# A change to a kernel

A Trainium2 kernel in Tile. Each change is traced through the code before it is run; then its result is given, and at the end why.

## The kernel

This version passes the check below. Parts that the changes do not touch are left out, as marked.

~~~python
import math
from contextlib import ExitStack
import concourse.bass as bass
import concourse.tile as tile
from concourse import bass_isa, mybir
from concourse._compat import with_exitstack
from concourse.masks import make_identity
F32 = mybir.dt.float32
BF16 = mybir.dt.bfloat16
I32 = mybir.dt.int32
AF = mybir.ActivationFunctionType
ALU = mybir.AluOpType
AX = mybir.AxisListType
ET = mybir.EngineType
PSUM = bass.MemoryType.PSUM
DRAM = bass.MemoryType.DRAM
P = 128
N = 3125
D = 256
NB = 25
NP = NB * P
LAST = N - (NB - 1) * P
BB = 5
E = 50000
EP, EC = 125, 400
NC = 391
NS = 416
G = 4
NE = 8
ES = 56
DX = D + 4
# ... lines 32 to 34 left out
LOW = -1e30
QS = NS // 4
RS = 16
NR = 40
# ... lines 39 to 46 left out
def bc(ap, shape):
    idx, full = [], []
    own = list(ap.shape)
    for n in shape:
        if n is None:
            idx.append(slice(None))
            full.append(own.pop(0))
        else:
            idx.append(None)
            full.append(n)
    assert not own
    return ap[tuple(idx)].to_broadcast(full)
class Net:
    def __init__(self, ctx, tc, a, out):
# ... lines 61 to 63 left out
        self.dram = ctx.enter_context(tc.tile_pool(name="dram", bufs=1, space=DRAM))
        self.ident = c.tile([P, P], F32, name="ident")
        make_identity(nc, self.ident)
        self.cols = c.tile([P, P], F32, name="cols")
        nc.gpsimd.iota(self.cols, pattern=[[1, P]], base=0, channel_multiplier=0,
                       allow_small_or_imprecise_dtypes=True)
        self.row = c.tile([P, 1], F32, name="row")
        nc.gpsimd.iota(self.row, pattern=[[0, 1]], base=0, channel_multiplier=1,
                       allow_small_or_imprecise_dtypes=True)
        self.before = c.tile([P, P], F32, name="before")
        nc.vector.tensor_scalar(self.before, self.cols, self.row, None, op0=ALU.is_lt)
        self.earlier = c.tile([P, P], F32, name="earlier")
        nc.vector.tensor_scalar(self.earlier, self.cols, self.row, None, op0=ALU.is_gt)
        self.real = c.tile([P, 1], F32, name="real")
        nc.vector.tensor_scalar(self.real, self.row, float(LAST), None, op0=ALU.is_lt)
        self.low = c.tile([P, NE, NE], F32, name="low")
        nc.gpsimd.iota(self.low, pattern=[[1, NE], [-1, NE]], base=0, channel_multiplier=0,
                       allow_small_or_imprecise_dtypes=True)
        nc.vector.tensor_scalar(self.low, self.low, 0.0, None, op0=ALU.is_gt)
        self.first = c.tile([P, NE], F32, name="first")
        nc.gpsimd.iota(self.first, pattern=[[NP, NE]], base=1, channel_multiplier=0,
                       allow_small_or_imprecise_dtypes=True)
        self.ones = c.tile([P, P], F32, name="ones")
# ... lines 87 to 94 left out
        nc.gpsimd.iota(self.goes, pattern=[[P, NB], [NP, 2]], base=0, channel_multiplier=1,
                       allow_small_or_imprecise_dtypes=True)
# ... lines 97 to 100 left out
    def pool(self, name, bufs, space=None, side=None):
        more = {} if space is None else dict(space=space)
        return self.tc.tile_pool(name=name, bufs=bufs, side=side, reuse_waits="tile", **more)
# ... lines 104 to 113 left out
    def rows(self, pool, name):
        w = self.a[name]
        n = w.shape[-1]
        t = pool.tile([P, n], F32, name=name + "_rows")
        self.nc.sync.dma_start(t, bass.AP(tensor=w.tensor, offset=w.offset, ap=[[0, P], [1, n]]))
        return t
    def edges(self):
        nc, tc, c = self.nc, self.tc, self.ec
        self.src = c.tile([P, NS], I32, name="src")
        self.dl = c.tile([P, NS], F32, name="dl")
        self.ew = c.tile([P, NS], F32, name="ew")
        self.blk = c.tile([1, NS], I32, name="blk")
        self.gathers = c.tile([1, 1], I32, name="gathers")
# ... lines 127 to 136 stand in the diff
            nc.sync.dma_start(dst, self.a["dst"])
            nxt = p.tile([EP, EC], I32, name="nxt")
# ... lines 139 to 142 left out
            srcs = p.tile([EP, EC], I32, name="srcs")
            nc.sync.dma_start(srcs, self.a["src"])
            ws = p.tile([EP, EC], F32, name="ws")
# ... lines 146 to 176 left out
        with self.pool("slot", 1, side="right") as p, self.pool("slot_ps", 1, PSUM) as ps:
            fl = p.tile([1, 2, NC], F32, name="fl")
# ... lines 179 to 225 left out
            for i in range(4):
                nc.gpsimd.indirect_dma_start(out=got[:, i, :], out_offset=None, in_=lv,
                                             in_offset=bass.IndirectOffsetOnAxis(ap=chunk[:, i:i + 1], axis=0))
            rows = p.tile([n, 3, 4, P], F32, name="rows")
# ... lines 230 to 248 left out
            for j, out in enumerate((self.src, self.dl, self.ew)):
                q = ps.tile([P, NS], F32, name="tr", bufs=2)
                for i in range(4):
                    nc.tensor.transpose(q[:, i * n:(i + 1) * n], rows[:, j, i, :], self.ident[:n, :n])
                nc.vector.tensor_copy(out, q)
            q = ps.tile([1, NS], F32, name="bt")
            for i in range(4):
                nc.tensor.matmul(q[:, i * n:(i + 1) * n], b[:, i:i + 1], self.ident[:n, :n], start=True, stop=True)
            nc.vector.tensor_copy(self.blk, q)
            self.runs(rows[:, 1], b)
# ... lines 259 to 265 stand in the diff
            nc.vector.tensor_scalar(after, dl, float(P), None, op0=ALU.is_ge)
            ends = p.tile([n, 2, 4], F32, name="ends")
            v = p.tile([n, 4, P], F32, name="v")
            nc.vector.scalar_tensor_tensor(v, before, 1000.0, dl, op0=ALU.mult, op1=ALU.add)
            nc.vector.tensor_reduce(ends[:, 0], v, axis=AX.X, op=ALU.min)
# ... lines 271 to 276 stand in the diff
            d = p.tile([n, 4, P], F32, name="d")
            nc.vector.memset(d[:, :, 0:1], 1.0)
            nc.vector.tensor_tensor(d[:, :, 1:], dl[:, :, 1:], dl[:, :, :P - 1], ALU.is_gt)
# ... lines 280 to 294 stand in the diff
            fl = p.tile([P, 2, NS], F32, name="fl2")
            for j in range(2):
                q = ps.tile([P, NS], F32, name="fl", bufs=2)
                for i in range(4):
                    nc.tensor.matmul(q[:, i * n:(i + 1) * n], wide[:, j, i, :], self.ident[:n, :n],
                                     start=True, stop=True)
                nc.scalar.copy(fl[:, j, :], q)
            first, last = fl[:NE, 0, :], fl[:NE, 1, :]
            nc.vector.memset(self.links, 1.0)
            nc.vector.tensor_tensor(self.links[:, 1, 1:], first[:, 1:], last[:, :NS - 1], ALU.not_equal)
# ... lines 305 to 335 stand in the diff
                self.pool("so_ps", 1, PSUM) as ps:
            di = p.tile([EP, EC], I32, name="di")
# ... lines 338 to 345 left out
            for b in range(nk):
                oh = p2.tile([EP, EC], F32, name="oh")
                nc.vector.tensor_scalar(oh, key, float(b), None, op0=ALU.is_equal, op1=ALU.add,
                                        accum_out=cnt[:, b:b + 1])
            after = p.tile([P, P], F32, name="after")
# ... lines 351 to 354 left out
            all_ = p.tile([P, nk], F32, name="all")
            nc.vector.tensor_copy(all_, q[:, 0, :])
            zero = p.tile([P, EC], F32, name="zero")
# ... lines 358 to 363 left out
            at = p.tile([EP, EC], F32, name="at")
            nc.vector.memset(at, 0.0)
            for b in range(nk):
                oh = p2.tile([EP, EC], F32, name="oh")
# ... lines 368 to 397 left out
        self.nc.scalar.activation(out, x, AF.Identity, bias=off[:, i:i + 1], scale=rs[:, i:i + 1])
# ... lines 399 to 406 left out
    def tok(self, q, xT, t, w, cols=slice(None), bias=None):
        nc, nk = self.nc, w.shape[1]
        if bias is not None:
            nc.tensor.matmul(q, self.ones3, bias, start=True, stop=False)
        for k in range(nk):
            nc.tensor.matmul(q, xT[:, k, t * P:(t + 1) * P], w[:, k, cols],
                             start=(k == 0 and bias is None), stop=(k == nk - 1))
    def three(self, row, out, left, parts, name):
        nc = self.nc
        for k in range(3):
            v = left if k else row
            nc.vector.tensor_copy(parts[:, k, :], v)
            if k < 2:
                nc.vector.tensor_tensor(left, v, parts[:, k, :], ALU.subtract)
        d = self.dram.tile(list(parts.shape), BF16, name=name)
        nc.sync.dma_start(d, parts)
        nc.sync.dma_start(out, d.rearrange("o k f -> (o k) f"))
        return out
# ... lines 425 to 436 left out
    def feat(self, q, xT, s, n, w, f0, more=()):
# ... lines 438 to 441 left out
    def norm_group(self, p, ps, b, keep_xn=False, each=None, turn=True):
# ... lines 443 to 457 left out
    def norm_x(self, ps=None, **how):
# ... lines 459 to 470 left out
    def one_hot(self, pool, g, cols=None, **more):
        oh = pool.tile([P, G, P], F32, name="oh", **more)
# ... lines 473 to 476 left out
        at = agg.rearrange("p t w -> p (t w)")[:, bass.ds(self.block_of(t, ET.DVE) * w, w)]
# ... lines 478 to 481 left out
    def gather_sum(self, pool, ps, table, w, agg, weighted=False, ahead=7, steps=None, cols=None):
# ... lines 483 to 485 left out
        for g in range(NS // G):
# ... lines 487 to 489 left out
                    m = pool.tile([P, n, w], F32, name="msg", bufs=ahead)
                self.gather(m[:, j % n, :], table, g * G + j)
                msg.append(m[:, j % n, :])
            if weighted and cols is not None:
                for j in range(G):
                    nc.scalar.mul(msg[j], msg[j], self.ew[:, g * G + j:g * G + j + 1])
                oh = self.one_hot(pool, g, cols, bufs=3)
            elif weighted:
                oh = pool.tile([P, G, P], F32, name="oh", bufs=3)
# ... lines 499 to 502 left out
            else:
                oh = self.one_hot(pool, g)
# ... lines 505 to 511 left out
    def sum_group(self, ps, oh, msg, w):
        n = 512 // w or 1
        out = []
        for j in range(G):
            if j % n == 0:
                q = ps.tile([P, 512], F32, name="g", bufs=4)
            r = q[:, (j % n) * w:(j % n + 1) * w]
# ... lines 519 to 525 stand in the diff
        M = nh * H
        lo, hi = ((self.lo_rows, self.hi_rows), (self.lo2_rows, self.hi2_rows))[kk - 1]
        rows = self.dram.tile([H, NS, P], F32, name=f"terms{H}")
        BG, LG = 1, 2
        tab = self.dram.tile([NP, H], F32, name=f"tab{H}")
        nc.sync.dma_start(tab.rearrange("(t p) h -> p t h", p=P), al)
        with self.pool("st", 1) as p, self.pool("st2", 2) as p2, \
# ... lines 533 to 546 left out
            dl = self.dl[:, 3 * QS:]
# ... lines 548 to 550 left out
            own = p.tile([P, 1], I32, name="own")
# ... lines 552 to 555 left out
            mine = p.tile([P, 1], F32, name="mine")
            nc.vector.tensor_copy(mine, own)
            head = p.tile([P, 1], F32, name="head")
# ... lines 559 to 572 left out
            def look_up(g):
                lw, hw = wide(lo, g, P, "lw"), wide(hi, g, M, "hw")
                oh = p2.tile([P, kk, G * P], BF16, name="ohl")
# ... lines 576 to 583 left out
            def select(g, hw, q):
                pr = p2.tile([P, G * P], F32, name="pr")
                picked = nc.vector.scalar_tensor_tensor(pr[:M], hw[:M], mine[:M], q[:M], op0=ALU.is_equal,
                                                        op1=ALU.mult)
                q3 = ps.tile([H, G * P], F32, name="q3")
                nc.tensor.matmul(q3, pick[:M], pr[:M], start=True, stop=True)
                if g % BG == 0:
                    self._out = p2.tile([H, BG * G * P], F32, name="outr")
                nc.scalar.copy(self._out[:, (g % BG) * G * P:(g % BG + 1) * G * P], q3)
                if g % BG == BG - 1:
# ... lines 594 to 600 stand in the diff
                part = ase[:, i * QS:(i + 1) * QS, :]
                if i < 3:
                    nc.sync.dma_start(v, rows[:, i * QS:(i + 1) * QS].rearrange("h t e -> t h e"))
                    nc.vector.tensor_tensor(v, v, bc(pen[:, i], [None, H, None]), ALU.add)
                else:
                    nc.vector.tensor_tensor(part, part, bc(far[:, 0], [None, None, H]), ALU.add)
                for h0 in range(0, H, 4):
                    q = ps.tile([P, 512], F32, name="tr")
                    for h in range(4):
                        if i < 3:
                            nc.tensor.transpose(q[:, h * QS:(h + 1) * QS], v[:, h0 + h, :], self.ident[:QS, :QS])
                        else:
                            nc.tensor.transpose(q[:QS, h * P:(h + 1) * P], part[:, :, h0 + h], self.ident)
                    if i < 3:
                        nc.scalar.copy(part[:, :, h0:h0 + 4], q[:, :4 * QS].rearrange("p (h t) -> p t h", h=4))
                    else:
# ... lines 617 to 625 stand in the diff
            for g in range(ng + 1):
                if g < ng:
# ... lines 628 to 630 left out
                done = g * G
                for i in range(2):
                    if (i + 1) * QS <= done - 3 * G < (i + 1) * QS + G:
                        scan(i)
                if g == (ng - 12 if H > 4 else ng):
                    with tc.issue_after(picked.ins):
# ... lines 637 to 709 stand in the diff
        state = {}
        heads = agg[:, :, :D].rearrange("p t (h c) -> p t h c", h=H)
        with ExitStack() as own:
            steps = side(own)
            msgs = own.enter_context(self.pool("msgs", 5))
            ps = own.enter_context(self.pool("gat_ps", 1, PSUM))
# ... lines 716 to 725 stand in the diff
                for j in range(n):
                    at = self.block_of(t0 + j, ET.Activation) * (6 * H)
                    nc.scalar.copy(rows[:, j, :], dmf[:, bass.ds(at, 6 * H)])
                state["pd", k] = pd, ohT, rows
            def look(k, i):
                pd, ohT, rows = state["pd", k]
                for j in range(i * G, (i + 1) * G):
                    nc.tensor.matmul(pd[:, j].rearrange("p s h k -> p (s h k)"), ohT[:, j, :], rows[:, j, :],
                                     start=True, stop=True)
            def weights(k):
                t0, n = k * Z * G, Z * G
# ... lines 737 to 746 stand in the diff
            def fetch(g):
                msg = msgs.tile([P, G, W], F32, name="msg")
                for j in range(G):
                    self.gather(msg[:, j, :D], htab, g * G + j)
                state["msg", g] = msg
            def scale(g):
                msg = state["msg", g]
# ... lines 754 to 762 stand in the diff
                out = []
                for j in range(G):
                    q = ps.tile([P, 512], F32, name="g", bufs=2)[:, :W]
                    nc.tensor.matmul(q, oh[:, j, :], msg[:, j, :], start=True, stop=True)
# ... lines 767 to 770 left out
            look(0, 1)
            weights(0)
# ... lines 773 to 783 stand in the diff
                    k = g // Z
                    if g % Z == 0:
# ... lines 786 to 796 left out
                    next(steps, None)
                if g < ng and during is not None:
# ... lines 799 to 824 stand in the diff
            for i in range(BB):
                nc.scalar.activation(o[:, i, :], o[:, i, :], AF.Identity, bias=off[:, i:i + 1], scale=rs[:, i:i + 1])
            between()
            nc.vector.tensor_tensor(o, o, bc(gamma, [None, BB, None]), ALU.mult)
            between()
            nc.vector.tensor_tensor(self.x[:, s], self.x[:, s], o, ALU.add)
            between()
            if then is not None:
# ... lines 833 to 845 left out
        nc.vector.tensor_reduce(m, v, axis=AX.X, op=ALU.add)
# ... lines 847 to 857 left out
    def through(self, pool, ps, wT, bd, w, own=False):
# ... lines 859 to 874 left out
    def key_values(self, mw, mp, ps, w, bias, gb, hc, bd, nb=BB):
# ... lines 876 to 886 left out
        zero = mw.tile([1, D], F32, name="zero")
# ... lines 888 to 929 left out
        nc.vector.tensor_scalar(nbv, bv, float(N), None, op0=ALU.mult)
# ... lines 931 to 945 left out
        mp = own.enter_context(self.pool("mix2", 2))
        mz = own.enter_context(self.pool("mix1", 1))
        ps = own.enter_context(self.pool("mix_ps", 2, PSUM))
        pre = "L0_mix_"
        w = self.weight(mw, pre + "w_qkv")
        bias = self.row_of_three(mw, pre + "b_kv")
# ... lines 952 to 988 left out
        pre = "L1_mix_"
# ... lines 990 to 1030 left out
    def mix2(self, mw, own):
        nc, tc = self.nc, self.tc
        mp = own.enter_context(self.pool("mix2", 2))
        mz = own.enter_context(self.pool("mix1", 1))
        ps = own.enter_context(self.pool("mix_ps", 2, PSUM))
        pre = "L2_mix_"
        w, wo = self.weight(mw, pre + "W_qkv"), self.weight(mw, pre + "W_out")
        bias, bq, bv = self.row_of_three(mw, pre + "b_qkv"), self.plain(mw, pre + "b_q"), self.plain(mw, pre + "b_v")
        fr = mw.tile([P, NB, 2], F32, name="fr")
        def steps():
            self.add_rows(mz, "L2_gnn_beta", pre + "b_out")
            self.centre(mz, w[:, :, :512], D)
            self.centre(mz, bias[0:1, None, :512], D)
            q = ps.tile([P, 512], F32, name="mm")
            for k in range(2):
# ... lines 1046 to 1059 stand in the diff
            for t in range(NB):
                n = LAST if t == NB - 1 else P
                q = ps.tile([P, 512], F32, name="mm")
                self.tok(q, self.xT, t, w, slice(0, 512), bias=bias3[:, :512])
                qk = mp.tile([P, 2, D], F32, name="qk")
                s2 = mp.tile([P, 2], F32, name="s2")
                for s in range(2):
                    nc.scalar.activation(qk[:, s, :], q[:, s * D:(s + 1) * D], AF.Square, accum_out=s2[:, s:s + 1])
# ... lines 1068 to 1111 left out
            for k in range(2):
# ... lines 1113 to 1115 left out
                nc.scalar.copy(vo[:, k, :], q)
            q = ps.tile([P, 512], F32, name="mm")[0:1, :D]
            for j in range(2):
                nc.tensor.matmul(q, bv[:, j:j + 1], wo[:, j, :], start=(j == 0), stop=(j == 1))
# ... lines 1120 to 1129 stand in the diff
                    nc.scalar.activation(q2[:, k, :n], q, AF.Square, bias=bq[:, k:k + 1])
                yield
                for i in range(n // P):
                    t = s // P + i
                    q = ps.tile([P, 512], F32, name="mm")
                    self.tok(q[:, :D], q2, i, ko)
                    self.tok(q[:, D:], self.xT, t, vo, bias=bo3)
# ... lines 1137 to 1141 left out
    def mix3(self, mw, own, ps):
        tc = self.tc
        mp = own.enter_context(self.pool("mix2", 2))
        mz = own.enter_context(self.pool("mix1", 1))
        pre = "L3_mix_"
# ... lines 1147 to 1166 left out
        parts = pool.tile([P, 3, f], BF16, name="sp3")
# ... lines 1168 to 1174 left out
    def mixture(self, whole, mark, pre, names, kind, gate, gate_b, H, act, twice=False, affine=None):
# ... lines 1176 to 1188 left out
        def begin(own, ps=None):
# ... lines 1190 to 1249 left out
            at = r.tile([P, BB, 2], F32, name="at")
            last = r.tile([P, BB], F32, name="last")
            nc.vector.tensor_reduce(last, pos, axis=AX.X, op=ALU.max)
            both = r.tile([P, BB], F32, name="both")
# ... lines 1254 to 1287 left out
                zero = p.tile([P, NE], F32, name="zero")
# ... lines 1289 to 1309 left out
                q = few.tile([P, ES], F32, name="own")
                nc.tensor.matmul(q, self.ones[0:1, :], place, start=True, stop=True)
                own, void = (p.tile([P, ES], F32, name=n) for n in ("own", "void"))
# ... lines 1313 to 1411 left out
        nc.vector.tensor_reduce(m, lg, axis=AX.X, op=ALU.max)
# ... lines 1413 to 1419 left out
        nc.vector.tensor_reduce(s, e, axis=AX.X, op=ALU.add)
        if guard:
            none = pool.tile([P, nb], F32, name="none")
# ... lines 1423 to 1428 left out
        other, own = bc(v, [None, None, n, None]), bc(v, [None, None, None, n])
# ... lines 1430 to 1436 left out
        nc.vector.tensor_reduce(sel, gt, axis=AX.X, op=ALU.add)
# ... lines 1438 to 1451 left out
                zeros = pool.tile([P, DX], F32, name="zeros")
# ... lines 1453 to 1480 left out
        pre = f"L1_gnn_c{i}_"
        w1, w2 = self.weight(pool, pre + "w1"), self.weight(pool, pre + "w2")
        b1, b2 = self.three_of(pool, pre + "b1"), self.plain(pool, pre + "b2")
        g, be = self.plain(pool, pre + "g"), self.plain(pool, pre + "b")
        tab = self.dram.tile([NP, D], F32, name=pre + "tab")
        agg = pool.tile([P, NB, D], F32, name="agg")
# ... lines 1487 to 1533 left out
            self.rooms = c.tile([P, NR, 2 * NB], BF16, name="rooms")
# ... lines 1535 to 1592 left out
        for t0, n in units:
# ... lines 1594 to 1621 left out
        pre = "L2_ffn_"
        p = whole.enter_context(self.pool("kept", 1, side="right"))
        lp = whole.enter_context(self.pool("kept2", 2, side="right"))
        ps = whole.enter_context(self.pool("kept_ps", 4, PSUM))
# ... lines 1626 to 1656 left out
                junk = lp.tile([P, D], F32, name="junk")
# ... lines 1658 to 1679 left out
                base = r.tile([P, 1], I32, name="base")
# ... lines 1681 to 1712 left out
                both = r.tile([P, 2, NB], F32, name="both")
# ... lines 1714 to 1750 left out
        junk = p.tile([P, NS], F32, name="junk")
# ... lines 1752 to 1754 left out
        nc.vector.tensor_scalar(diag, self.ident, col, None, op0=ALU.mult)
# ... lines 1756 to 1766 left out
        zero = p.tile([P, NB], F32, name="zero")
# ... lines 1768 to 1778 left out
        nc.vector.tensor_reduce(blk, le, axis=AX.X, op=ALU.add)
        for of, to in ((start, s), (first[:, :NB], f), (first[:, 1:], e)):
# ... lines 1781 to 1783 left out
        nc.vector.scalar_tensor_tensor(s, s, float(RS), f, op0=ALU.mult, op1=ALU.add)
        nc.vector.tensor_tensor(slots, e, s, ALU.subtract)
        nc.vector.tensor_scalar(s, s, float(NS), None, op0=ALU.min)
# ... lines 1787 to 1794 left out
        W = NR * RS
        n = RB * RS
        M = NB * n
        at, slots = (p.tile(s, t, name=x) for s, t, x in (([1, NR], I32, "at"), ([P, NR], F32, "slots")))
        ident, ones, less = (p.tile([P, P], BF16, name=x) for x in ("identb", "onesb", "lessb"))
# ... lines 1800 to 1876 left out
    def counts(self, p, ps, cols):
# ... lines 1878 to 1890 left out
        for u in range(NR):
            T = p.tile([P, NB, P], BF16, name="T", bufs=2)
# ... lines 1893 to 1935 left out
            def three(v, *to):
                for k, t in enumerate(to):
                    nc.scalar.copy(t, v)
                    if k < 2:
                        nc.vector.tensor_tensor(v, v, t, ALU.subtract)
# ... lines 1941 to 2117 left out
    def layer3(self):
        nc, tc = self.nc, self.tc
        with ExitStack() as whole:
            begin, route, rest = self.mixture(whole, 2, "L3_ffn_", ("W1", "b1", "W2", "b2"), "again", "L3_ffn_Wr",
# ... lines 2122 to 2131 left out
            with cmp.Else():
                self.dense3(begin, route)
            yield
            rest()
    def store(self):
        nc = self.nc
        o = self.out
# ... lines 2139 to 2145 stand in the diff
        self.long, self.short, self.names = long, short, names
    def tile(self, shape, dtype, name, **more):
        long = name in self.names or name.startswith("L")
        return (self.long if long else self.short).tile(shape, dtype, name=name, **more)
@with_exitstack
def tile_gps(ctx: ExitStack, tc: tile.TileContext, a: dict, out: bass.AP):
    net = Net(ctx, tc, a, out)
    net.deg = net.c.tile([P, NB], F32, name="deg")
    with net.pool("edges", 1) as net.ec:
        with net.pool("xT", 1) as net.xp:
            net.xT = net.xp.tile([P, 2, NP], F32, name="xT")
            last = net.layer3()
# ... lines 2158 to 2222 left out
~~~

## The check

Each version is built for the chip and then run in the instruction-level simulator with its race detector on. The run must end, and the outputs must be finite and agree with the reference within bounds. A version can fail by a data race, a semaphore race, a deadlock, NaN or inf, wrong values, a read of memory that it has not written, or a refusal by the build. The simulator fills memory that was never written with NaN and refuses most reads of bytes that still belong to an earlier tile. Tile gives a tile its slot at its first write; tiles of one tag take their slots in the order in which the code first writes them, while other ready work may be reordered; a deadlock over slots is found when the kernel is built. The race detector takes semaphore waits and drains, with what follows from them, as order. Queue order serves between TensorE's matmuls and transposes, except in the row-tile case below; on another engine it does not order a compute instruction's write after an earlier compute instruction's read, whatever the distance. It also counts as data races, when nothing orders them, two engines on one PSUM bank and 32-partition quadrant, reads included; two matmuls from different row tiles of one tiling mode into one bank and quadrant; and two Pool instructions in which different Q7 cores both read or both write the same 16 partitions, the cores being counted from each operand's start partition. A wait on an engine's compute instruction covers its earlier compute instructions. Most reads of SBUF or PSUM bytes last written under another tensor's name are refused, padding included.

## Change 1, to the kernel above

~~~diff
--- before.py
+++ after.py
@@ -127,10 +127,10 @@
         self.counted = self.dram.tile([NP, NB * P], BF16, name="counted")
         self.dl_rows, self.lo_rows, self.hi_rows, self.lo2_rows, self.hi2_rows = (
             self.dram.tile([NS, P], BF16, name=n) for n in ("dl_rows", "lo_rows", "hi_rows", "lo2_rows", "hi2_rows"))
-        self.marks = self.rc.tile([QS, 3, 4, P], F32, name="marks")
+        self.marks = self.rc.tile([QS, 2, 4, P], F32, name="marks")
+        self.sides = self.rc.tile([QS, 2, 4, P], BF16, name="sides")
         self.links = self.rc.tile([NE, 2, NS], F32, name="links")
-        self.last = self.rc.tile([P, NB], I32, name="last")
-        self.none = self.rc.tile([P, NB], F32, name="none")
+        self.islast = self.rc.tile([P, NS], BF16, name="islast")
         listed = self.dram.tile([NC * P, 4], F32, name="listed")
         with self.pool("edge", 1, side="right") as p:
             dst = p.tile([EP, EC], I32, name="dst")
@@ -259,7 +259,8 @@
     def runs(self, dl, b):
         nc, tc, n = self.nc, self.tc, QS
         with self.pool("run", 1, side="right") as p, self.pool("run_ps", 1, PSUM) as ps:
-            reset, pen, later = (self.marks[:, i] for i in range(3))
+            reset, pen = (self.marks[:, i] for i in range(2))
+            later, earlier = (self.sides[:, i] for i in range(2))
             before = p.tile([n, 4, P], F32, name="before")
             nc.vector.tensor_scalar(before, dl, 0.0, None, op0=ALU.is_lt)
             after = p.tile([n, 4, P], F32, name="after")
@@ -271,6 +272,8 @@
             nc.vector.tensor_tensor(later, v, bc(ends[:, 0], [None, None, P]), ALU.is_gt)
             nc.vector.scalar_tensor_tensor(v, after, -1000.0, dl, op0=ALU.mult, op1=ALU.add)
             nc.vector.tensor_reduce(ends[:, 1], v, axis=AX.X, op=ALU.max)
+            nc.vector.tensor_tensor(earlier, v, bc(ends[:, 1], [None, None, P]), ALU.is_lt)
+            nc.vector.tensor_scalar(earlier, earlier, LOW, None, op0=ALU.mult)
             nc.vector.tensor_tensor(before, before, after, ALU.add)
             nc.vector.tensor_scalar(pen, before, LOW, None, op0=ALU.mult)
             nc.vector.tensor_scalar(later, later, LOW, None, op0=ALU.mult)
@@ -280,15 +283,8 @@
             nc.vector.tensor_tensor(v, d, before, ALU.is_gt)
             nc.vector.memset(v[:, :, 0:1], 1.0)
             nc.vector.tensor_scalar(reset, v, LOW, None, op0=ALU.mult)
-            g = p.tile([n, 4, P], F32, name="g")
             b128 = p.tile([n, 4], F32, name="b128")
             nc.vector.tensor_scalar(b128, b, float(P), None, op0=ALU.mult)
-            nc.vector.tensor_tensor(g, dl, bc(b128, [None, None, P]), ALU.add)
-            nc.vector.tensor_scalar(before, before, 1.0, -1e6, op0=ALU.min, op1=ALU.mult)
-            nc.vector.tensor_tensor(g, g, before, ALU.add)
-            nc.vector.tensor_scalar(g, g, -1.0, None, op0=ALU.max)
-            table = self.dram.tile([NS, P], F32, name="nodes")
-            nc.sync.dma_start(table.rearrange("(k t) e -> t k e", k=4), g)
             nc.vector.tensor_tensor(ends, ends, bc(b128, [None, 2, None]), ALU.add)
             wide = p.tile([n, 2, 4, P], F32, name="wide")
             nc.vector.tensor_copy(wide, bc(ends, [None, None, None, P]))
@@ -305,31 +301,20 @@
             nc.vector.tensor_tensor(self.links[:, 0, 1:], first[:, 1:], last[:, 1:], ALU.not_equal)
             nc.vector.tensor_tensor(self.links[:, 0, :], self.links[:, 0, :], self.links[:, 1, :], ALU.max)
             nc.vector.tensor_scalar(self.links, self.links, LOW, None, op0=ALU.mult)
-            node = p.tile([P, NB], F32, name="node")
-            nc.gpsimd.iota(node, pattern=[[P, NB]], base=0, channel_multiplier=1, allow_small_or_imprecise_dtypes=True)
-            k = p.tile([P, NB], F32, name="k")
-            for t in range(NB):
-                junk = p.tile([P, NS], F32, name="junk", bufs=2)
-                nc.vector.tensor_scalar(junk, fl[:, 0, :], node[:, t:t + 1], None, op0=ALU.is_le, op1=ALU.add,
-                                        accum_out=k[:, t:t + 1])
-            nc.vector.tensor_scalar(k, k, -1.0, 0.0, op0=ALU.add, op1=ALU.max)
-            ki = p.tile([P, NB], I32, name="ki")
-            nc.vector.tensor_copy(ki, k)
-            at = p.tile([P, NB, P], F32, name="at")
-            for t in range(NB):
-                nc.gpsimd.indirect_dma_start(out=at[:, t, :], out_offset=None, in_=table,
-                                             in_offset=bass.IndirectOffsetOnAxis(ap=ki[:, t:t + 1], axis=0))
-            places = p.tile([P, P], F32, name="places")
-            nc.vector.tensor_scalar(places, self.cols, 1.0, None, op0=ALU.add)
-            for t in range(NB):
-                nc.vector.scalar_tensor_tensor(at[:, t, :], at[:, t, :], node[:, t:t + 1], places,
-                                               op0=ALU.is_equal, op1=ALU.mult)
-            e = p.tile([P, NB], F32, name="e")
-            nc.vector.tensor_reduce(e, at, axis=AX.X, op=ALU.max)
-            nc.vector.tensor_scalar(self.none, e, 0.0, LOW, op0=ALU.is_equal, op1=ALU.mult)
-            nc.vector.tensor_scalar(e, e, -1.0, 0.0, op0=ALU.add, op1=ALU.max)
-            nc.vector.scalar_tensor_tensor(e, k, float(P), e, op0=ALU.mult, op1=ALU.add)
-            nc.vector.tensor_copy(self.last, e)
+            ends_here = p.tile([1, NS], F32, name="ends_here")
+            nc.vector.memset(ends_here[:, NS - 1:], 1.0)
+            nc.vector.tensor_scalar(ends_here[:, :NS - 1], self.links[0:1, 1, 1:], 0.0, None, op0=ALU.is_lt)
+            q = ps.tile([n, 4], F32, name="eh")
+            for i in range(4):
+                nc.tensor.matmul(q[:, i:i + 1], ends_here[:, i * n:(i + 1) * n], self.ones[0:1, 0:1],
+                                 start=True, stop=True)
+            nc.vector.tensor_copy(v[:, :, :P - 1], d[:, :, 1:])
+            nc.vector.tensor_copy(v[:, :, P - 1], q)
+            nc.vector.tensor_tensor(v, v, before, ALU.is_gt)
+            q = ps.tile([P, NS], F32, name="fl", bufs=2)
+            for i in range(4):
+                nc.tensor.transpose(q[:, i * n:(i + 1) * n], v[:, i, :], self.ident[:n, :n])
+            nc.vector.tensor_copy(self.islast, q)
     def sort_by(self, rec, nk, what, to):
         nc, tc = self.nc, self.tc
         with self.pool("so", 1) as p, self.pool("so2", 2) as p2, \
@@ -519,7 +504,7 @@
             self.summed = self.nc.tensor.matmul(r, oh[:, j, :], msg[j], start=True, stop=True)
             out.append(r)
         return out
-    def source_terms(self, pool, al, H, ase, segm):
+    def source_terms(self, pool, al, H, ase, mxe):
         nc, tc = self.nc, self.tc
         kk = 2 if H > 4 else 1
         nh = (NB + kk - 1) // kk
@@ -594,7 +579,13 @@
                     s, n = g // BG * BG * G, (g % BG + 1) * G
                     nc.sync.dma_start(rows[:, s:s + n].rearrange("h t e -> h (t e)"), self._out[:, :n * P])
                 return picked
-            reset, pen, later = (self.marks[:, i] for i in range(3))
+            reset, pen = (self.marks[:, i] for i in range(2))
+            later, earlier = (self.sides[:, i] for i in range(2))
+            behind = self.marks.rearrange("t i j e -> t (i j e)")
+            between = p.tile([H, NS], F32, name="between")
+            nc.vector.memset(between[:, NS - 1:], LOW)
+            nc.vector.tensor_tensor(between[:, :NS - 1], self.links[:H, 0, :NS - 1], self.links[:H, 1, 1:], ALU.add)
+            begs = p.tile([H, NS], F32, name="begs")
             vals, ends = {}, p.tile([H, NS], F32, name="ends")
             def scan(i):
                 v = p.tile([QS, H, P], F32, name=f"v{i}")
@@ -617,9 +608,15 @@
                         nc.scalar.copy(v[:, h0:h0 + 4, :], q[:QS].rearrange("t (h e) -> t h e", h=4))
                 for h in range(H):
                     nc.vector.tensor_tensor_scan(v[:, h, :], reset[:, i], v[:, h, :], LOW, ALU.add, ALU.max)
-                q = ps.tile([H, QS], F32, name="ce", bufs=1)
-                nc.tensor.transpose(q, v[:, :, P - 1], self.ident[:QS, :QS])
-                nc.vector.tensor_copy(ends[:, i * QS:(i + 1) * QS], q)
+                for h in range(H):
+                    at = i * P + 1
+                    nc.vector.tensor_tensor_scan(v[:, h, ::-1], behind[:, at:at + P][:, ::-1], v[:, h, ::-1], LOW,
+                                                 ALU.add, ALU.max)
+                q = ps.tile([H, 2, QS], F32, name="ce", bufs=1)
+                nc.tensor.transpose(q[:, 0], v[:, :, P - 1], self.ident[:QS, :QS])
+                nc.tensor.transpose(q[:, 1], v[:, :, 0], self.ident[:QS, :QS])
+                nc.vector.tensor_copy(ends[:, i * QS:(i + 1) * QS], q[:, 0])
+                nc.vector.tensor_copy(begs[:, i * QS:(i + 1) * QS], q[:, 1])
                 vals[i] = v
             held = {}
             ng = 3 * QS // G
@@ -637,73 +634,73 @@
                         scan(3)
             scan(2)
             nc.vector.tensor_tensor_scan(ends, self.links[:H, 0, :], ends, LOW, ALU.add, ALU.max)
-            over = p.tile([H, NS], F32, name="over")
-            nc.vector.memset(over[:, 0:1], LOW)
-            nc.vector.tensor_tensor(over[:, 1:], ends[:, :NS - 1], self.links[:H, 1, 1:], ALU.add)
-            q = ps.tile([QS, 4, H], F32, name="ov", bufs=1)
+            nc.vector.tensor_tensor_scan(begs[:, ::-1], between[:, ::-1], begs[:, ::-1], LOW, ALU.add, ALU.max)
+            over = p.tile([H, 2, NS], F32, name="over")
+            nc.vector.memset(over[:, 0, 0:1], LOW)
+            nc.vector.memset(over[:, 1, NS - 1:], LOW)
+            nc.vector.tensor_tensor(over[:, 0, 1:], ends[:, :NS - 1], self.links[:H, 1, 1:], ALU.add)
+            nc.vector.tensor_tensor(over[:, 1, :NS - 1], begs[:, 1:], self.links[:H, 1, 1:], ALU.add)
+            q = ps.tile([QS, 4, 2, H], F32, name="ov", bufs=1)
             for i in range(4):
-                nc.tensor.transpose(q[:, i, :], over[:, i * QS:(i + 1) * QS], self.ident[:H, :H])
-            ov = p.tile([QS, 4, H], F32, name="ovs")
+                for j in range(2):
+                    nc.tensor.transpose(q[:, i, j, :], over[:, j, i * QS:(i + 1) * QS], self.ident[:H, :H])
+            ov = p.tile([QS, 4, 2, H], F32, name="ovs")
             nc.vector.tensor_copy(ov, q)
             for i in range(4):
-                r = p.tile([QS, P, H], F32, name="r", bufs=8 // H)
-                for h in range(H):
-                    nc.vector.scalar_tensor_tensor(r[:, :, h], later[:, i], ov[:, i, h:h + 1], vals[i][:, h, :],
-                                                   op0=ALU.add, op1=ALU.max)
-                nc.sync.dma_start(segm[i * QS * P:(i + 1) * QS * P].rearrange("(t e) h -> t (e h)", e=P),
-                                  r.rearrange("t e h -> t (e h)"))
+                v = vals[i]
+                for h0 in range(0, H, 4):
+                    q = ps.tile([P, 512], F32, name="tr")
+                    for h in range(h0, h0 + 4):
+                        for j, mark in enumerate((later, earlier)):
+                            nc.vector.scalar_tensor_tensor(v[:, h, :], mark[:, i], ov[:, i, j, h:h + 1], v[:, h, :],
+                                                           op0=ALU.add, op1=ALU.max)
+                        nc.tensor.transpose(q[:, (h - h0) * QS:(h - h0 + 1) * QS], v[:, h, :], self.ident[:QS, :QS])
+                    nc.scalar.copy(mxe[:, i * QS:(i + 1) * QS, h0:h0 + 4],
+                                   q[:, :4 * QS].rearrange("p (h t) -> p t h", h=4))
     def gat(self, pool, pre, H, tiny, side, deg=None, after=None, during=None):
         nc, tc = self.nc, self.tc
         C = D // H
-        W = D + H + (deg is not None)
+        W = D + 2 * H + 1
         wd = self.a[pre + "W"]
+        htab = self.dram.tile([NP, D], F32, name=pre + "htab")
+        agg = pool.tile([P, NB, W], F32, name="agg")
+        al = pool.tile([P, 2, NB, H], F32, name="al")
+        both = pool.tile([P, NS, 2, H], F32, name="ase")
+        begin = ExitStack()
+        pool, whole = begin.enter_context(self.pool("head", 1)), pool
         w = pool.tile([P, 2, D + 2 * H], F32, name=pre + "W")
         nc.sync.dma_start(w[:, :, :D], wd.rearrange("(k p) f -> p k f", p=P))
         att = [self.rows(pool, pre + "att_src"), self.rows(pool, pre + "att_dst")]
-        bias, gamma = self.rows(pool, pre + "bias"), self.rows(pool, pre + "gamma")
+        bias = pool.tile([1, D + 2 * H], F32, name="bias")
+        nc.vector.memset(bias[:, D:], 0.0)
+        nc.sync.dma_start(bias[:, :D], self.a[pre + "bias"])
         for s in range(2):
             pr = pool.tile([P, 2, D], F32, name="pr", bufs=1)
             nc.vector.tensor_tensor(pr, w[:, :, :D], bc(att[s], [None, 2, None]), ALU.mult)
             nc.vector.tensor_reduce(w[:, :, D + s * H:D + (s + 1) * H], pr.rearrange("p t (h c) -> p t h c", h=H),
                                     axis=AX.X, op=ALU.add)
-        htab = self.dram.tile([NP, D], F32, name=pre + "htab")
-        segm = self.dram.tile([NS * P, H], F32, name=pre + "segm")
-        agg = pool.tile([P, NB, W], F32, name="agg")
-        al = pool.tile([P, 2, NB, H], F32, name="al")
-        ase = pool.tile([P, NS, H], F32, name="ase")
         with self.pool("gat_ps", 3, PSUM) as ps:
             for b in range(0, NB, BB):
                 for t in range(b, b + BB):
                     q = ps.tile([P, 512], F32, name="mm")[:, :D + 2 * H]
-                    self.tok(q, self.xT, t, w)
+                    nc.tensor.matmul(q, self.ones[0:1, :P], bias, start=True, stop=False)
+                    for k in range(2):
+                        nc.tensor.matmul(q, self.xT[:, k, t * P:(t + 1) * P], w[:, k, :], start=False, stop=(k == 1))
                     nc.scalar.copy(agg[:, t, :D], q[:, :D])
                     nc.vector.tensor_copy(al[:, :, t, :], q[:, D:].rearrange("p (s h) -> p s h", s=2))
                 nc.sync.dma_start(htab[b * P:(b + BB) * P].rearrange("(t p) f -> p t f", p=P), agg[:, b:b + BB, :D])
-        self.source_terms(pool, al[:, 0], H, ase, segm)
-        mx = pool.tile([P, NB, H], F32, name="mx")
-        for t in range(NB):
-            nc.gpsimd.indirect_dma_start(out=mx[:, t, :], out_offset=None, in_=segm,
-                                         in_offset=bass.IndirectOffsetOnAxis(ap=self.last[:, t:t + 1], axis=0))
-        nc.vector.tensor_tensor(mx, mx, bc(self.none, [None, None, H]), ALU.add)
-        nc.vector.tensor_tensor(mx, mx, al[:, 0], ALU.max)
+                nc.gpsimd.memset(agg[:, b:b + BB, :], 0.0)
+        begin.close()
+        pool = whole
         dm3 = pool.tile([P, NB, 2, H, 3], BF16, name="dm3")
-        ws = pool.tile([P, NB, H], F32, name="ws")
-        once = ExitStack()
-        op = once.enter_context(self.pool("once", 1))
-        dm = op.tile([P, NB, 2, H], F32, name="dm")
-        nc.vector.tensor_copy(dm[:, :, 0, :], al[:, 1])
-        nc.vector.tensor_tensor(mx, mx, al[:, 1], ALU.add)
-        nc.vector.scalar_tensor_tensor(dm[:, :, 1, :], mx, 0.2, mx, op0=ALU.mult, op1=ALU.max)
-        left = op.tile([P, NB, 2, H], F32, name="left")
-        for i in range(3):
-            v = left if i else dm
-            nc.vector.tensor_copy(dm3[..., i], v)
-            if i < 2:
-                nc.vector.tensor_tensor(left, v, dm3[..., i], ALU.subtract)
-        nc.vector.tensor_tensor(ws, al[:, 0], al[:, 1], ALU.add)
-        nc.vector.scalar_tensor_tensor(ws, ws, 0.2, ws, op0=ALU.mult, op1=ALU.max)
-        nc.vector.tensor_tensor(ws, ws, dm[:, :, 1, :], ALU.subtract)
-        once.close()
+        with self.pool("once", 1) as op:
+            left = op.tile([P, NB, 2, H], F32, name="left")
+            nc.vector.tensor_copy(left, al.rearrange("p s t h -> p t s h"))
+            for i in range(3):
+                nc.vector.tensor_copy(dm3[..., i], left)
+                if i < 2:
+                    nc.vector.tensor_tensor(left, left, dm3[..., i], ALU.subtract)
+        self.source_terms(pool, al[:, 0], H, both[:, :, 0, :], both[:, :, 1, :])
         dmf = dm3.rearrange("p t s h k -> p (t s h k)")
         Z = 2
         ng = NS // G
@@ -716,10 +713,10 @@
             pds = [ps.tile([P, Z * G, 2, H, 3], F32, name=f"pd{i}") for i in range(2)]
             def terms(k):
                 t0, n = k * Z * G, Z * G
-                dr = pool.tile([P, n, P], BF16, name="dr")
+                dr = pool.tile([P, n, P], BF16, name="dr", bufs=1)
                 rows = self.dl_rows[t0:t0 + n]
                 nc.sync.dma_start(dr, bass.AP(tensor=rows.tensor, offset=rows.offset, ap=[[0, P], [P, n], [1, P]]))
-                ohT = pool.tile([P, n, P], BF16, name="ohT")
+                ohT = pool.tile([P, n, P], BF16, name="ohT", bufs=1)
                 nc.vector.tensor_scalar(ohT, dr, self.row, None, op0=ALU.is_equal)
                 pd = pds[k % 2]
                 rows = pool.tile([P, n, 6 * H], BF16, name="stage")
@@ -737,10 +734,13 @@
                 pd4 = state.pop(("pd", k))[0]
                 pd = pool.tile([P, n, 2, H], F32, name="pds")
                 nc.vector.tensor_reduce(pd, pd4, axis=AX.X, op=ALU.add)
+                mine = both[:, t0:t0 + n]
+                nc.vector.tensor_tensor(mine[:, :, 1, :], mine[:, :, 1, :], pd[:, :, 0, :], ALU.max)
+                zs = pool.tile([P, n, 2, H], F32, name="zs")
+                nc.vector.tensor_tensor(zs, mine, bc(pd[:, :, 1, :], [None, None, 2, None]), ALU.add)
+                nc.vector.scalar_tensor_tensor(zs, zs, 0.2, zs, op0=ALU.mult, op1=ALU.max)
                 z = pool.tile([P, n, H], F32, name="z")
-                nc.vector.tensor_tensor(z, ase[:, t0:t0 + n, :], pd[:, :, 0, :], ALU.add)
-                nc.vector.scalar_tensor_tensor(z, z, 0.2, z, op0=ALU.mult, op1=ALU.max)
-                nc.vector.tensor_tensor(z, z, pd[:, :, 1, :], ALU.subtract)
+                nc.vector.tensor_tensor(z, zs[:, :, 0, :], zs[:, :, 1, :], ALU.subtract)
                 al_ = pool.tile([P, n, H], F32, name="alpha")
                 nc.scalar.activation(al_, z, AF.Exp)
                 state["w", k] = al_
@@ -754,9 +754,10 @@
                 al_ = state["w", g // Z][:, (g % Z) * G:(g % Z + 1) * G, :]
                 mh = msg[:, :, :D].rearrange("p j (h c) -> p j h c", h=H)
                 nc.vector.tensor_tensor(mh, mh, bc(al_, [None, None, None, C]), ALU.mult)
-                nc.vector.tensor_copy(msg[:, :, D:D + H], al_)
-                if deg is not None:
-                    nc.vector.memset(msg[:, :, D + H:], 1.0)
+                nc.scalar.copy(msg[:, :, D:D + H], al_)
+                nc.vector.tensor_tensor(msg[:, :, D + H:D + 2 * H], both[:, g * G:(g + 1) * G, 1, :],
+                                        bc(self.islast[:, g * G:(g + 1) * G], [None, None, H]), ALU.mult)
+                nc.vector.memset(msg[:, :, D + 2 * H:], 1.0)
                 state["oh", g] = self.one_hot(pool, g)
             def sums(g):
                 oh, msg = state.pop(("oh", g)), state.pop(("msg", g))
@@ -773,11 +774,6 @@
             terms(1)
             look(1, 0)
             look(1, 1)
-            nc.scalar.activation(ws, ws, AF.Exp)
-            nc.vector.tensor_tensor(heads, heads, bc(ws, [None, None, None, C]), ALU.mult)
-            nc.vector.tensor_copy(agg[:, :, D:D + H], ws)
-            if deg is not None:
-                nc.vector.memset(agg[:, :, D + H:], 0.0)
             for g in range(ng + 1):
                 if g < ng:
                     fetch(g)
@@ -799,26 +795,55 @@
                     during(g)
             for _ in steps:
                 pass
+        room = both.rearrange("p t s h -> p (t s h)")
+        slots = 4 if H > 4 else 2
+        own = room[:, :slots * BB * D].rearrange("p (k t f) -> p k t f", k=slots, f=D)
+        at = slots * BB * D
+        m, part, ws = (room[:, at + i * NB * H:at + (i + 1) * NB * H].rearrange("p (t h) -> p t h", h=H)
+                       for i in range(3))
+        at += 3 * NB * H
+        gamma, none = room[:, at:at + D], room[:, at + D:at + D + NB]
+        g = self.a[pre + "gamma"]
+        nc.sync.dma_start(gamma, bass.AP(tensor=g.tensor, offset=g.offset, ap=[[0, P], [1, D]]))
         if deg is not None:
-            nc.vector.tensor_copy(deg, agg[:, :, D + H])
+            nc.vector.tensor_copy(deg, agg[:, :, D + 2 * H])
+        nc.vector.tensor_scalar(none, agg[:, :, D + 2 * H], 1.0, -1.0, op0=ALU.min, op1=ALU.add)
+        nc.vector.tensor_tensor(m, al[:, 0], bc(none, [None, None, H]), ALU.mult)
+        nc.vector.tensor_tensor(m, agg[:, :, D + H:D + 2 * H], m, ALU.subtract)
+        nc.vector.tensor_tensor(m, m, al[:, 1], ALU.add)
+        nc.vector.scalar_tensor_tensor(m, m, 0.2, m, op0=ALU.mult, op1=ALU.max)
+        nc.vector.tensor_tensor(ws, al[:, 0], al[:, 1], ALU.add)
+        nc.vector.scalar_tensor_tensor(ws, ws, 0.2, ws, op0=ALU.mult, op1=ALU.max)
+        nc.vector.tensor_tensor(ws, ws, m, ALU.subtract)
+        nc.scalar.activation(ws, ws, AF.Exp)
         if tiny:
-            nc.vector.tensor_scalar(ws, agg[:, :, D:D + H], tiny, None, op0=ALU.add)
-            nc.vector.reciprocal(ws, ws)
+            nc.vector.scalar_tensor_tensor(part, agg[:, :, D:D + H], tiny, ws, op0=ALU.add, op1=ALU.add)
         else:
-            nc.vector.reciprocal(ws, agg[:, :, D:D + H])
+            nc.vector.tensor_tensor(part, agg[:, :, D:D + H], ws, ALU.add)
+        nc.vector.reciprocal(part, part)
+        nc.vector.tensor_tensor(ws, ws, part, ALU.mult)
+        self.gat_end(pool, agg, heads, htab, H, own, part, ws, gamma, after)
+    def gat_end(self, pool, agg, heads, htab, H, rooms, part, ws, gamma, after):
+        nc = self.nc
+        C = D // H
         then, between = after() if after is not None else (None, None)
         between = between or (lambda: None)
         for b in range(0, NB, BB):
             s = slice(b, b + BB)
-            if H > 4 or b < 2 * BB:
-                nc.vector.tensor_tensor(heads[:, s], heads[:, s], bc(ws[:, s], [None, None, None, C]), ALU.mult)
-            else:
-                for t in range(b, b + BB):
-                    for h in range(H):
-                        nc.scalar.mul(heads[:, t, h, :], heads[:, t, h, :], ws[:, t, h:h + 1])
+            own = rooms[:, b // BB % rooms.shape[1]]
+            nc.sync.dma_start(own, htab[b * P:(b + BB) * P].rearrange("(t p) f -> p t f", p=P))
+            oh = own.rearrange("p t (h c) -> p t h c", h=H)
+            few = BB if H == 4 else 2
+            for t in range(few):
+                for h in range(H):
+                    nc.scalar.mul(oh[:, t, h, :], oh[:, t, h, :], ws[:, b + t, h:h + 1])
+            if few < BB:
+                nc.vector.tensor_tensor(oh[:, few:], oh[:, few:], bc(ws[:, b + few:b + BB], [None, None, None, C]),
+                                        ALU.mult)
+            nc.vector.tensor_tensor(heads[:, s], heads[:, s], bc(part[:, s], [None, None, None, C]), ALU.mult)
             o = agg[:, s, :D]
             between()
-            nc.vector.tensor_tensor(o, o, bc(bias, [None, BB, None]), ALU.add)
+            nc.vector.tensor_tensor(o, o, own, ALU.add)
             mv, rs = self.stats(pool, lambda i: agg[:, b + i, :D], BB, "gat")
             off = pool.tile([P, BB], F32, name="off")
             nc.vector.scalar_tensor_tensor(off, mv[:, :, 0], -1.0, rs, op0=ALU.mult, op1=ALU.mult)
@@ -1046,14 +1071,14 @@
                 nc.tensor.matmul(q[:, k:k + 1], bias[0:1, k * P:(k + 1) * P], self.ones[0:1, 0:1], start=True, stop=True)
             nc.vector.tensor_copy(bq, q[:, :2])
             def room():
-                return mp.tile([P, 2, 512], F32, name="q2")[0:1].rearrange("o k f -> o (k f)")
+                return mp.tile([P, 2, 512], F32, name="q2", bufs=1)[0:1].rearrange("o k f -> o (k f)")
             bias3 = bias.bitcast(BF16)
+            zero = mz.tile([1, 512], F32, name="zero")
             for f, n in ((0, 512), (512, 256)):
                 parts = room().bitcast(BF16)[:, :3 * n].rearrange("o (k f) -> o k f", k=3)
-                self.three(bias[0:1, f:f + n], bias3[:, f:f + n], room()[:, :n], parts, f"qkv_b3_{f}")
+                self.three(bias[0:1, f:f + n], bias3[:, f:f + n], zero[:, :n], parts, f"qkv_b3_{f}")
             yield
             acc = ps.tile([P, 2, D], F32, name="acc", bufs=1)
-            zero = mz.tile([1, 512], F32, name="zero")
             nc.vector.memset(zero, 0.0)
             nc.tensor.matmul(acc.rearrange("p k f -> p (k f)"), self.ones[0:1, :], zero, start=True, stop=False)
             tot = ps.tile([1, D], F32, name="tot", bufs=1)
@@ -1120,10 +1145,10 @@
             bo = mz.tile([3, D], F32, name="bo")
             nc.scalar.copy(bo[0:1], q)
             parts = room().bitcast(BF16)[:, :3 * D].rearrange("o (k f) -> o k f", k=3)
-            bo3 = self.three(bo[0:1], bo.bitcast(BF16)[:, :D], room()[:, :D], parts, "out_b3")
+            bo3 = self.three(bo[0:1], bo.bitcast(BF16)[:, :D], zero[:, :D], parts, "out_b3")
             yield
             for s, n in SUPER:
-                q2 = mp.tile([P, 2, 512], F32, name="q2")
+                q2 = mp.tile([P, 2, 512], F32, name="q2", bufs=1)
                 for k in range(2):
                     q = ps.tile([P, 512], F32, name="mm")[:, :n]
                     self.feat(q, self.xT, s, n, w, k * P)
@@ -2139,7 +2164,7 @@
         for b in range(0, NB - 1, 6):
             nc.sync.dma_start(o[b * P:(b + 6) * P].rearrange("(t p) f -> p t f", p=P), self.x[:, b:b + 6, :])
         nc.sync.dma_start(o[(NB - 1) * P:N], self.x[:LAST, NB - 1, :])
-GAT_ONE = ("agg", "al", "mx", "ase", "dm3", "ws", "zeros")
+GAT_ONE = ("agg", "al", "ase", "dm3", "zeros")
 CONV_ONE = ("agg",)
 class Pools:
     def __init__(self, long, short, names):
~~~

### Trace

1. The diff by hunk.
 - Edge set-up: `marks` goes from [104,3,4,128] to [104,2,4,128]. New are `sides` (bf16) and `islast` [128,416] bf16; `last` and `none` go.
 - `runs`: adds `earlier`, drops the node table and its gathers, adds PSUM tag `eh`, a third use of tag `fl`, and writes `islast`.
 - `source_terms`: takes `mxe`, adds `between` and `begs`, a reversed scan per head, a wider `ce` and `ov`, and transposes into `mxe` in place of the DRAM `segm`.
 - `gat`: W = D+2H+1, `both` [128,416,2,H], a scoped `head` pool, bias folded into the matmul, `agg` zeroed, `dm3` built from `al`.
 - - Edge loop: `dr` and `ohT` get one buffer, `zs` is new, and msg gains the max columns and, where `deg` is None too, the count column.
 - Tail: views of `both` serve as rooms; `gat_end` reads `htab` back.
 - `mix2`: `q2` gets one buffer and `zero` serves as the residual.
 - `GAT_ONE` loses `mx` and `ws`.

2. `earlier`. It is computed from `v = after*-1000 + dl` after `ends[:, 1]` is reduced and before `v` is reused. Edges of the last run give equality, hence 0; earlier runs and after-padding give LOW. `later` does the same for the first run. LOW in bf16 is still about -1e30 and finite.

3. `islast`. Does `before` still hold the right mask? The removed line that scaled it by -1e6 is gone, so it remains the sum of the before and after masks. For e < 127, `v = d[e+1] > before[e]` marks the end of a run. Column 127 comes from `ends_here`, which is 1 where `links[0:1, 1, s+1] < 0`, after `links` was multiplied by LOW. Column 415 is memset to 1. The four `eh` matmuls have K=1, M=104 and N=1, each writing its own column with start=True, so none accumulates on another. A run that continues into the next slot is not marked; padding is 0 because d ≤ 1 = before.

4. PSUM in `runs`. `fl` keeps 2 banks and `eh` adds one. `slot_ps` is still open around the call, with `tr` (2) and `bt` (1) printed. That makes 6 of 8 banks. Other tags of `slot_ps` lie in the parts left out, so the total cannot be formed; the printed ones fit.

5. The reversed scan. `behind[:, at:at + P][:, ::-1]` with at = i*128+1. For i=0 it covers elements 1..128, and element 128 is reset[1][0] = LOW. For i=3 it covers 385..512, where 512 is pen[0][0], 0 or LOW, in bounds and written. That element meets the initial LOW, and the max with v discards it. Position e uses reset[e+1], the boundary between e and e+1, as it should. Input and output are the same reversed view, each element read before its own result is written. A step of -1 is an ordinary element step in the access pattern.

6. Slot links. Backward, slot s passes begs[s+1] on only if s is one run and joins s+1: `between = links0[s] + links1[s+1]`. links0 is also LOW where s does not join s-1. Does that lose a maximum? In that case begs[s] is wanted by nobody, since over[1,s-1] adds links1[s] = LOW. over[1,s] itself uses begs[s+1] directly. The last column of `between` is memset, as are both end columns of `over`. A slot with before-padding starts at a block boundary, so its LOW in begs is not linked either. The suspicion closes.

7. `ce` is [H,2,104], 832 bytes per partition; `ov` is 4*2*8*4 = 256 bytes. Both fit one bank. `tr` takes 4*104 = 416 columns. v holds values down to about -3e30; identity transposes leave them finite. `mxe` receives all 416 slots over i=0..3 and all heads in groups of four, so the plane is completely written. Plane 0 is filled by the same writes to `ase`, now with slot stride 2H; the printed ones index only slices.

8. `gat` head. `bias[:, D:]` is memset and `[:, :D]` loaded. The bias matmul opens with start=True and two more accumulate, so htab = h + bias, while al receives 0 from the bias. The DMA of `agg` to htab reads before `gpsimd.memset` of that block, a WAR which Tile waits on. The memset covers all W columns, SBUF only, legal for GpSimd. The bias input's DRAM rank is not printed; a [1,D] view matches.

9. Weights. dm3 holds al src in s=0 and al dst in s=1, in three bf16 parts. `pd[:, :, 0]` is the node's own source term, so the max includes the self loop. zs adds al dst to both planes and applies the leaky slope; z is their difference. For padding, plane 0 is near -1e30, pd is 0 and plane 1 is at least 0, so exp gives 0 and no inf.
 msg takes al_, islast*max and 1.0 over D..D+2H; with H=8, W = 273 ≤ 512 columns. Each node with edges has exactly one islast edge.

10. One buffer for `dr`, `ohT`: does a later `terms` precede a pending `look`? The printed prologue issues look(0,1), then terms(1), then both look(1, ·) before the loop, so ohT is free for the next terms. The loop's own calls are left out; the prologue's order suggests no two live ohT tiles.

11. Tail. With H=8, `both` has 6656 floats per partition and uses 5120+600+281 = 6001. With H=4 it has 3328 and uses 2560+300+281 = 3141. Both fit, and they are views of one tensor, so no foreign name is read. gamma's DMA must wait for the last read in scale of the part of `both` that it overwrites, which Tile tracks. `none` is 0 or -1, so m becomes al src where deg = 0, else the maximum. part = 1/(sum+ws[+tiny]); output = part*sum + ws*part*own, with the bias weighted by the same normaliser. The old code's value follows, up to tiny. own, part, ws and gamma are all written before gat_end reads them.

12. `mix2`. `three` writes `left` before reading it; `zero` is then memset before the acc matmul, with WAW tracked. The second use of zero comes after that matmul. With q2 at one buffer, parts is the only live tile and its DMA releases it; each SUPER trip finishes its `tok` calls before the next q2. No cycle shows.

13. Space. `both` adds 13,312 bytes at H=8 and agg 800 to 900. Released are w, att, bias and pr after `head`, the gamma tile, mx, ws, a dr/ohT buffer of 2 KiB each, a q2 buffer of 4 KiB and r. The pools' totals are left out, so no sum against the limit can be formed.

14. Weighing. No printed line gives a fault. The riskiest new access is the shifted, reversed `behind` read with its run past reset into pen, closed by `at = i * P + 1` within 1024 elements and the LOW start. What remains is the unseen bank count and SBUF total. The forecast is a pass.

Verdict before the run: it passes the check (chance of passing: 70 in 100).

### Result

The version passed the check. It also gave the right result on a Trainium2 chip.

## Why change 1 passed

A near version deadlocked:

~~~text
DeadlockException: Deadlock detected!
Tile q2_43802 (needed by I-43804, InstTensorTensor from kernel.py::405) is waiting for a slot of tag 'q2' (without tag= or offset=, a tile's tag is its name) of pool 'mix2' (bufs=1); all of that tag's slots are held by q2_43801.
If the tiles on a line above must be live at the same time, raise bufs= for their tag or give some of them another tag.
  line 2244, in kernel: with _tile.TileContext(nc) as tc:
~~~

From that version to this one:

~~~diff
--- before.py
+++ after.py
@@ -1146,5 +1146,5 @@
             nc.scalar.copy(bo[0:1], q)
             parts = room().bitcast(BF16)[:, :3 * D].rearrange("o (k f) -> o k f", k=3)
-            bo3 = self.three(bo[0:1], bo.bitcast(BF16)[:, :D], room()[:, :D], parts, "out_b3")
+            bo3 = self.three(bo[0:1], bo.bitcast(BF16)[:, :D], zero[:, :D], parts, "out_b3")
             yield
             for s, n in SUPER:
~~~

The easiest place to break is `mix2`, where the change gives every `q2` tile one slot (`name="q2", bufs=1`). The pool `mix2` has two buffers, so in the kernel before the change `parts` and `left`, both from `room()`, could be live together.

In `three`, `nc.vector.tensor_copy(parts[:, k, :], v)` comes first and takes the only slot. The subtract into `left` is next, while `parts` is still needed by that subtract, by later copies and by `nc.sync.dma_start(d, parts)`. Therefore `left` must not be a `q2` tile.

The line that keeps this right is `bo3 = self.three(bo[0:1], bo.bitcast(BF16)[:, :D], zero[:, :D], parts, "out_b3")`. `zero` is a tile of `mz` under another tag, and the earlier bias splits use it as well.

The near version passed `room()[:, :D]` there. Its message says that q2_43802, needed by I-43804 (an InstTensorTensor), waits on the slot held by q2_43801. By the code these are `left` and `parts`: the waiting instruction is the subtract into `left`, and the one line that differs takes `left` out of `q2`.

The rule comes from the message and the check: a tile takes a slot at its first write, and tiles that must be live together need as many slots of their tag. Reusing `zero` is harmless by the printed lines: its memset and the `acc` matmul come before `out_b3` in program order, and `three` writes `left` before reading it.

The trace in hindsight. The forecast was right. Step 12 decided it: "parts is the only live tile and its DMA releases it" is the very condition the near version broke, although step 14 ranked the `behind` read as riskier.

Step 7 is false in "v holds values down to about -3e30": for the first three quarters `v` starts near -1e30 from one `pen`, and each later update is a max; only the added operand, LOW plus `ov`, can reach about -3e30. The fourth quarter takes its mask from `far`, whose making is not printed.

Step 10 rested on the loop's left-out calls, step 6 on an unprinted slot layout for before-padding, and steps 4 and 13 on totals that cannot be formed. The pass settles the doubts of steps 4, 10 and 13 for this build.

To carry over. When a tag is cut to one buffer, list every helper call that receives two tiles of that tag, and check that no second tile is first written while the first still has a reader to come.
